# A change to a kernel

A Trainium2 kernel in Tile for eight cores. Each change is traced through the code before it is run; then its result is given, and at the end why.

## The inputs

From the reference program:

~~~python
kernel_name = 'mk_conv_seq_d2_conv_nchw256_8c2a18'
~~~

The reference program's inputs, by name, type and shape, before any split over the cores:

~~~text
x: bfloat16 [4, 256, 56, 56]
L0_conv_w1: bfloat16 [128, 256]
L0_conv_b1: bfloat16 [128]
L0_conv_g1: bfloat16 [128]
L0_conv_be1: bfloat16 [128]
L0_conv_w2: bfloat16 [128, 4, 3, 3]
L0_conv_b2: bfloat16 [128]
L0_conv_g2: bfloat16 [128]
L0_conv_be2: bfloat16 [128]
L0_conv_w3: bfloat16 [32, 256, 4]
L0_conv_b3: bfloat16 [32, 256]
L0_conv_g3: bfloat16 [32, 256]
L0_conv_be3: bfloat16 [32, 256]
L0_conv_g4: bfloat16 [256]
L0_conv_be4: bfloat16 [256]
L1_conv_Wq: bfloat16 [256, 256]
L1_conv_Wk: bfloat16 [256, 256]
L1_conv_Wv: bfloat16 [256, 256]
L1_conv_gamma: bfloat16 [1]
~~~

## The kernel

This version passes the check below.

~~~python
import ml_dtypes
import numpy as np
from concourse import bass, mybir
from concourse.libnrt import (
    PhysicalAddress,
    get_dma_mask_from_physical,
    logical_to_physical_core_id,
)
F32 = mybir.dt.float32
BF = mybir.dt.bfloat16
AF = mybir.ActivationFunctionType
OP = mybir.AluOpType
AX = mybir.AxisListType
ET = mybir.EngineType
GROUPS = [list(range(8))]
NPOS = 12544.0
NCH = 4
CW = 392
OWN = 1568
KEYS = 3136
MT = 25
EPS = 1e-5
ACT_PATHS = 18
SHIFT = 5.75
DEN_MIN = 1e-30
DEN_MAX = 1e36
def input_shard_spec():
    return {"x": (("core_a", "core_b"), None, None, None)}
def _consts():
    f = np.zeros((128, 128 + 128 + 32 + 8), np.float32)
    f[:, 0:128] = np.eye(128)
    k = np.arange(128)
    f[:, 128:256] = k[:, None] // 4 == k[None, :] // 4
    f[:, 256:288] = k[:, None] // 4 == np.arange(32)[None, :]
    f[:, 288:296] = (k[:, None] // 4) % 8 == np.arange(8)[None, :]
    e = np.zeros((32, 5, 128), np.float32)
    for h in range(4):
        e[np.arange(32), h, 4 * np.arange(32) + h] = 1.0
    e[:, 4, :] = e[:, 0:4, :].sum(1)
    b = np.zeros((128, 640 + 128), np.float32)
    b[:32, :640] = e.reshape(32, 640)
    b[:, 640:768] = np.eye(128)
    m = np.zeros((2, 128, 2), np.float32)
    m[0, :, 1] = 1.0
    m[1, :, 0] = 1.0
    return f, b.astype(ml_dtypes.bfloat16), m
def _peer_sends(tc, cc, src, dst, sem):
    for arm in tc.SwitchCoreId([ET.Pool], n=128):
        me = arm.pa.phys
        pa = PhysicalAddress.from_phys(me ^ 1)
        cc.remote_dma(
            dst, src, remote_sem=sem, pid=pa.pnc, routing_id=pa.rid,
            dma_engine_mask=get_dma_mask_from_physical(me, me ^ 1),
        )
def kernel(tc, ins, outs):
    nc = tc.nc
    out = outs[0]
    x = ins["x"]
    cf, cb, cm = _consts()
    cf_d = nc.inline_tensor(cf, name="cf32")
    cb_d = nc.inline_tensor(cb, name="cbf16")
    cm_d = nc.inline_tensor(cm, name="cmask")
    half = nc.sync.partition_id() % 2
    with tc.tile_pool(name="main", bufs=1) as P:
        X = P.tile([128, 2, 28, 56], BF, name="X")
        XH = P.tile([128, 2, 2, 56], BF, name="XH")
        w1n = P.tile([128, 256], BF, name="w1n")
        CF = P.tile([128, 296], F32, name="CF")
        CB = P.tile([128, 768], BF, name="CB")
        CM = P.tile([128, 2], F32, name="CM")
        own = x[:, :, bass.ds(half * 28, 28), :].rearrange("o (k p) h w -> p (o k) h w", p=128)
        nc.sync.dma_start(out=w1n[:], in_=ins["L0_conv_w1"][:, :])
        nc.sync.dma_start(out=CB[:], in_=cb_d[:, :])
        nc.sync.dma_start(out=X[:], in_=own)
        for s in range(2):
            row = x[:, :, bass.ds(half * 27 + 28 * s, 1), :].rearrange("o (k p) h w -> p (o k) (h w)", p=128)
            nc.sync.dma_start(out=XH[:, :, s, :], in_=row)
        nc.sync.dma_start(out=CM[:], in_=cm_d[bass.ds(half, 1), :, :].rearrange("o p f -> p (o f)"))
        nc.scalar.dma_start(out=CF[:], in_=cf_d[:, :])
        def vec(name, n, tag):
            t = P.tile([128, n], BF, name=tag + "b")
            nc.scalar.dma_start(out=t[:], in_=ins[name][:].rearrange("(k p) -> p k", p=128))
            f = P.tile([128, n], F32, name=tag)
            nc.vector.tensor_copy(out=f[:], in_=t[:])
            return f
        w2n = P.tile([128, 36], BF, name="w2n")
        nc.scalar.dma_start(out=w2n[:], in_=ins["L0_conv_w2"][:, :, :, :].rearrange("k i a b -> k (i a b)"))
        g1 = vec("L0_conv_g1", 1, "g1")
        be1 = vec("L0_conv_be1", 1, "be1")
        g2 = vec("L0_conv_g2", 1, "g2")
        be2 = vec("L0_conv_be2", 1, "be2")
        w3n = P.tile([32, 256, 4], BF, name="w3n")
        nc.scalar.dma_start(out=w3n[:], in_=ins["L0_conv_w3"][:, :, :])
        g3n = P.tile([32, 2, 256], BF, name="g3n")
        nc.scalar.dma_start(out=g3n[:, 0, :], in_=ins["L0_conv_g3"][:, :])
        nc.scalar.dma_start(out=g3n[:, 1, :], in_=ins["L0_conv_be3"][:, :])
        g4 = vec("L0_conv_g4", 2, "g4")
        be4 = vec("L0_conv_be4", 2, "be4")
        Wn = P.tile([128, 3, 2, 256], BF, name="Wn")
        for i, n in enumerate(("L1_conv_Wq", "L1_conv_Wk", "L1_conv_Wv")):
            nc.scalar.dma_start(out=Wn[:, i], in_=ins[n][:, :].rearrange("(k p) c -> p k c", p=128))
        gam = P.tile([128, 1], BF, name="gam")
        nc.scalar.dma_start(out=gam[:], in_=ins["L1_conv_gamma"][:].unsqueeze(0).broadcast_to([128, 1]))
        gamf = P.tile([128, 1], F32, name="gamf")
        nc.vector.tensor_copy(out=gamf[:], in_=gam[:])
        idf = CF[:, 0:128]
        gsum = CF[:, 128:256]
        mask = CF[:, 256:288]
        mask8 = CF[:, 288:296]
        idb = CB[:, 640:768]
        def sel(h):
            return CB[0:32, h * 128:(h + 1) * 128]
        RC = P.tile([128, NCH, 8, CW], F32, name="RC")
        nc.vector.memset(RC[:], 0.0)
        ones = P.tile([128, 128], BF, name="ones")
        nc.vector.memset(ones[:], 1.0)
        onesf = P.tile([128, 128], F32, name="onesf")
        nc.vector.memset(onesf[:], 1.0)
        eps = P.tile([128, 1], F32, name="eps")
        nc.vector.memset(eps[:], EPS)
        def all_reduce(ps, stat, k, tag):
            tp = ps.tile([128, 512], F32, name="ps")
            nc.tensor.transpose(tp[0:k, 0:128], stat, idf)
            snd = P.tile([k, 128], F32, name="snd" + tag)
            rcv = P.tile([k, 8, 128], F32, name="rcv" + tag)
            nc.vector.tensor_copy(out=snd[:], in_=tp[0:k, 0:128])
            with tc.collective(replica_groups=GROUPS, shared_outs=[rcv[:]], sems=1) as cc:
                inc = cc.remote_dma_broadcast_einops(rcv[:], snd[:], remote_sem=cc.sems[0], repeat="R p f -> S p R f")
                cc.wait_inc(cc.sems[0], inc, acquire=[rcv[:]])
            o = ps.tile([128, 512], F32, name="ps")
            for r in range(8):
                nc.tensor.matmul(o[:, 0:k], lhsT=rcv[:, r, :], rhs=CF[0:k, 0:k], start=(r == 0), stop=(r == 7))
            return o
        def bn_coeffs(ps, mv, g, be, w, tag, stat=None):
            tot = all_reduce(ps, mv, 2 * w, tag)
            t = P.tile([128, w, 2], F32, name="t" + tag)
            nc.vector.tensor_scalar(out=t[:], in0=tot[:, 0:2 * w].rearrange("p (w s) -> p w s", s=2), scalar1=0.125, scalar2=None, op0=OP.mult)
            a = P.tile([128, w], F32, name="a" + tag)
            d = P.tile([128, w], F32, name="d" + tag)
            m, q = t[:, :, 0], t[:, :, 1]
            nc.vector.tensor_tensor(out=a[:], in0=m, in1=m, op=OP.mult)
            nc.vector.tensor_tensor(out=a[:], in0=q, in1=a[:], op=OP.subtract)
            nc.scalar.activation(out=a[:], in_=a[:], func=AF.Sqrt, bias=eps[:], scale=1.0)
            nc.vector.reciprocal(out=a[:], in_=a[:])
            nc.vector.tensor_tensor(out=a[:], in0=a[:], in1=g[:], op=OP.mult)
            nc.vector.tensor_tensor(out=d[:], in0=a[:], in1=m, op=OP.mult)
            nc.vector.tensor_tensor(out=d[:], in0=be[:], in1=d[:], op=OP.subtract)
            return a, d
        def local_stats(parts, tag):
            st = P.tile([128, len(parts), 6], F32, name="st" + tag)
            for i, p in enumerate(parts):
                nc.vector.bn_stats(out=st[:, i, :], in_=p)
            mv = P.tile([128, 2], F32, name="mv" + tag)
            nc.vector.bn_aggr(out=mv[:], in_=st[:])
            nc.vector.scalar_tensor_tensor(out=mv[:, 1:2], in0=mv[:, 0:1], scalar=mv[:, 0:1], in1=mv[:, 1:2], op0=OP.mult, op1=OP.add)
            return mv
        Y1 = P.tile([128, 30, 58], BF, name="Y1")
        nc.gpsimd.memset(Y1[:], 0.0)
        Y2 = P.tile([128, 13, 128], BF, name="Y2")
        Y2f = Y2[:].rearrange("p a b -> p (a b)")
        nc.gpsimd.memset(Y2[:, 12, :], 0.0)
        w1T = P.tile([128, 2, 128], BF, name="w1T")
        BD = P.tile([128, 9, 32, 4], BF, name="BD")
        w2T = P.tile([128, 9, 128], BF, name="w2T")
        W3T = P.tile([128, 256], F32, name="W3T")
        G3b = P.tile([128, 256], F32, name="G3b")
        be3T = P.tile([128, 2, 32], F32, name="be3T")
        mu0 = P.tile([128, 2], F32, name="mu0")
        W3E = P.tile([128, 8, 256], BF, name="W3E")
        dT = P.tile([128, 2, 32], F32, name="dT")
        ndT = P.tile([128, 2, 32], F32, name="ndT")
        cst = P.tile([128, 2], F32, name="cst")
        WvT = P.tile([128, 2, 256], F32, name="WvT")
        BT = P.tile([128, 2, 256], BF, name="BT")
        nS = P.tile([128, 1], F32, name="nS")
        with tc.psum_pool(name="psA", bufs=8) as ps:
            tp = ps.tile([128, 1024], BF, name="ps")
            for k in range(2):
                nc.tensor.transpose(tp[:, k * 128:(k + 1) * 128], w1n[:, k * 128:(k + 1) * 128], idb)
            nc.vector.tensor_copy(out=w1T[:], in_=tp[:, 0:256].rearrange("p (a b) -> p a b", a=2))
            y1 = []
            for t in range(4):
                y = ps.tile([128, 512], F32, name="ps")
                for k in range(2):
                    nc.tensor.matmul(y[:, 0:CW], lhsT=w1T[:, k, :], rhs=X[:, k, 7 * t:7 * t + 7, :].rearrange("p a b -> p (a b)"), start=(k == 0), stop=(k == 1))
                y1.append(y)
            yh = ps.tile([128, 512], F32, name="ps")
            for k in range(2):
                nc.tensor.matmul(yh[:, 0:112], lhsT=w1T[:, k, :], rhs=XH[:, k, :, :].rearrange("p a b -> p (a b)"), start=(k == 0), stop=(k == 1))
            mv1 = local_stats([y[:, 0:CW] for y in y1], "1")
            for t in range(9):
                nc.gpsimd.tensor_tensor(
                    out=BD[:, t], in0=w2n[:].rearrange("p (i t) -> p t i", t=9)[:, t:t + 1, :].broadcast_to([128, 32, 4]),
                    in1=mask.unsqueeze(2).broadcast_to([128, 32, 4]), op=OP.mult)
            a1, d1 = bn_coeffs(ps, mv1[:], g1, be1, 1, "1")
            for t0, n in ((0, 8), (8, 1)):
                tp = ps.tile([128, 1024], BF, name="ps")
                for t in range(n):
                    nc.tensor.transpose(tp[:, t * 128:(t + 1) * 128], BD[:, t0 + t].rearrange("p a b -> p (a b)"), idb)
                nc.vector.tensor_copy(out=w2T[:, t0:t0 + n, :], in_=tp[:, 0:n * 128].rearrange("p (a b) -> p a b", b=128))
            am = P.tile([128, 2], F32, name="am")
            dm = P.tile([128, 2], F32, name="dm")
            nc.vector.tensor_scalar(out=am[:], in0=CM[:], scalar1=a1[:], scalar2=None, op0=OP.mult)
            nc.vector.tensor_scalar(out=dm[:], in0=CM[:], scalar1=d1[:], scalar2=None, op0=OP.mult)
            for s in range(2):
                nc.scalar.activation(out=Y1[:, 29 * s, 1:57], in_=yh[:, 56 * s:56 * s + 56], func=AF.Relu, bias=dm[:, s:s + 1], scale=am[:, s:s + 1])
            for t in range(4):
                nc.scalar.activation(out=Y1[:, 1 + 7 * t:8 + 7 * t, 1:57], in_=y1[t][:, 0:CW].rearrange("p (a b) -> p a b", b=56), func=AF.Relu, bias=d1[:], scale=a1[:])
            zc = []
            for t in range(4):
                z = ps.tile([128, 512], F32, name="ps")
                for tap in range(9):
                    ky, kx = tap // 3, tap % 3
                    nc.tensor.matmul(z[:, 0:CW].rearrange("p (a b) -> p a b", b=56), lhsT=w2T[:, tap, :], rhs=Y1[:, 7 * t + ky:7 * t + ky + 7, kx:kx + 56], start=(tap == 0), stop=(tap == 8))
                zc.append(z)
            mv2 = local_stats([z[:, 0:CW] for z in zc], "2")
            a2, d2 = bn_coeffs(ps, mv2[:], g2, be2, 1, "2")
            for t in range(4):
                nc.scalar.activation(out=Y2f[:, CW * t:CW * t + CW], in_=zc[t][:, 0:CW], func=AF.Relu, bias=d2[:], scale=a2[:])
            w3p = ps.tile([128, 512], F32, name="ps")
            for h in range(4):
                nc.tensor.matmul(w3p[:, 0:256], lhsT=sel(h), rhs=w3n[:, :, h], start=(h == 0), stop=(h == 3))
            nc.tensor.matmul(w3p[:, 256:512], lhsT=sel(4), rhs=g3n[:, 0, :], start=True, stop=True)
            nc.vector.tensor_copy(out=W3T[:], in_=w3p[:, 0:256])
            nc.vector.tensor_copy(out=G3b[:], in_=w3p[:, 256:512])
            tp = ps.tile([128, 1024], BF, name="ps")
            for i in range(2):
                for k in range(2):
                    nc.tensor.transpose(tp[:, (2 * i + k) * 32:(2 * i + k) * 32 + 32], g3n[:, i, k * 128:(k + 1) * 128], idb[0:32, 0:32])
            nc.vector.tensor_copy(out=be3T[:], in_=tp[:, 64:128].rearrange("p (k q) -> p k q", k=2))
            mu = P.tile([128, 2, 32], F32, name="mu")
            nc.scalar.activation(out=mu[:], in_=tp[:, 0:64].rearrange("p (k q) -> p k q", k=2), func=AF.Abs, scale=0.8)
            nc.vector.tensor_tensor(out=mu[:], in0=mu[:], in1=be3T[:], op=OP.add)
            nc.vector.tensor_reduce(out=mu0[:], in_=mu[:], axis=AX.X, op=OP.add)
            tp2 = ps.tile([128, 1024], BF, name="ps")
            for k in range(2):
                for m in range(2):
                    nc.tensor.transpose(tp2[:, m * 256 + k * 128:m * 256 + k * 128 + 128], Wn[:, 2, k, m * 128:(m + 1) * 128], idb)
            nc.vector.tensor_scalar(out=WvT[:], in0=tp2[:, 0:512].rearrange("p (a b) -> p a b", a=2), scalar1=gamf[:], scalar2=None, op0=OP.mult)
            bp = ps.tile([128, 512], F32, name="ps")
            for m in range(2):
                for k in range(2):
                    nc.tensor.matmul(bp[:, m * 256:(m + 1) * 256], lhsT=Wn[:, 0, k, m * 128:(m + 1) * 128], rhs=Wn[:, 1, k, :], start=(k == 0), stop=(k == 1))
            nc.vector.tensor_copy(out=BT[:], in_=bp[:].rearrange("p (a b) -> p a b", a=2))
            SQ = P.tile([128, 2, 256], BF, name="SQ")
            for k in range(2):
                nc.scalar.activation(out=SQ[:, k, :], in_=BT[:, k, :], func=AF.Square, scale=g4[:, k:k + 1])
            sp = ps.tile([128, 512], F32, name="ps")
            for m in range(2):
                for k in range(2):
                    nc.tensor.matmul(sp[:, m:m + 1], lhsT=SQ[:, k, m * 128:(m + 1) * 128], rhs=ones[:, 0:1], start=(k == 0), stop=(k == 1))
            sg = P.tile([128, 2], F32, name="sg")
            nc.vector.tensor_tensor(out=sg[:], in0=g4[:], in1=g4[:], op=OP.mult)
            nc.vector.tensor_tensor(out=sg[:], in0=sg[:], in1=sp[:, 0:2], op=OP.mult)
            sp2 = ps.tile([128, 512], F32, name="ps")
            for k in range(2):
                nc.tensor.matmul(sp2[:, 0:1], lhsT=onesf[:], rhs=sg[:, k:k + 1], start=(k == 0), stop=(k == 1))
            nc.scalar.activation(out=nS[:], in_=sp2[:, 0:1], func=AF.Sqrt, scale=SHIFT * SHIFT)
            nc.vector.tensor_scalar(out=nS[:], in0=nS[:], scalar1=-1.0, scalar2=None, op0=OP.mult)
            YT = P.tile([128, 13, 129], BF, name="YT")
            nc.gpsimd.memset(YT[:], 1.0)
            for t0, n in ((0, 4), (4, 4), (8, 4), (12, 1)):
                tp = ps.tile([128, 1024], BF, name="ps")
                for t in range(n):
                    nc.tensor.transpose(tp[:, t * 128:t * 128 + 128], Y2[:, t0 + t, :], idb)
                nc.vector.tensor_copy(out=YT[:, t0:t0 + n, 0:128], in_=tp[:, 0:128 * n].rearrange("p (a b) -> p a b", b=128))
            gp = ps.tile([128, 512], F32, name="ps")
            for t in range(13):
                nc.tensor.matmul(gp[:, 0:129], lhsT=YT[:, t, 0:128], rhs=YT[:, t, :], start=(t == 0), stop=(t == 12))
            gm = P.tile([128, 32, 4], F32, name="gm")
            g5 = P.tile([128, 5], F32, name="g5")
            nc.vector.tensor_tensor(out=gm[:], in0=gp[:, 0:128].rearrange("p (g j) -> p g j", j=4), in1=mask.unsqueeze(2).broadcast_to([128, 32, 4]), op=OP.mult)
            nc.vector.tensor_reduce(out=g5[:, 0:4], in_=gm[:].rearrange("p g j -> p j g"), axis=AX.X, op=OP.add)
            nc.vector.tensor_copy(out=g5[:, 4:5], in_=gp[:, 128:129])
            tot = all_reduce(ps, g5[:], 5, "3")
            T5 = P.tile([128, 5], F32, name="T5")
            nc.vector.tensor_scalar(out=T5[:], in0=tot[:, 0:5], scalar1=1.0 / NPOS, scalar2=None, op0=OP.mult)
            GB = P.tile([128, 32, 4], F32, name="GB")
            nc.vector.tensor_tensor(out=GB[:], in0=mask.unsqueeze(2).broadcast_to([128, 32, 4]), in1=T5[:, 0:4].unsqueeze(1).broadcast_to([128, 32, 4]), op=OP.mult)
            tw = ps.tile([128, 512], F32, name="ps")
            nc.tensor.matmul(tw[:, 0:256], lhsT=GB[:].rearrange("p g j -> p (g j)"), rhs=W3T[:], start=True, stop=True)
            pm = P.tile([128, 2, 256], F32, name="pm")
            nc.vector.tensor_tensor(out=pm[:, 0, :], in0=tw[:, 0:256], in1=W3T[:], op=OP.mult)
            nc.vector.tensor_scalar(out=pm[:, 1, :], in0=W3T[:], scalar1=T5[:, 4:5], scalar2=None, op0=OP.mult)
            qm = ps.tile([128, 512], F32, name="ps")
            nc.tensor.matmul(qm[:], lhsT=gsum, rhs=pm[:].rearrange("p a b -> p (a b)"), start=True, stop=True)
            A3 = P.tile([128, 256], F32, name="A3")
            nc.scalar.activation(out=A3[:], in_=qm[:, 256:512], func=AF.Square)
            nc.vector.tensor_tensor(out=A3[:], in0=qm[:, 0:256], in1=A3[:], op=OP.subtract)
            nc.scalar.activation(out=A3[:], in_=A3[:], func=AF.Sqrt, bias=eps[:], scale=1.0)
            nc.vector.reciprocal(out=A3[:], in_=A3[:])
            nc.vector.tensor_tensor(out=A3[:], in0=A3[:], in1=G3b[:], op=OP.mult)
            nc.vector.tensor_tensor(out=A3[:], in0=A3[:], in1=W3T[:], op=OP.mult)
            for q in range(8):
                nc.vector.tensor_scalar(out=W3E[:, q, :], in0=A3[:], scalar1=mask8[:, q:q + 1], scalar2=None, op0=OP.mult)
            MD = P.tile([128, 32], F32, name="MD")
            nc.vector.tensor_scalar(out=MD[:], in0=mask, scalar1=T5[:, 4:5], scalar2=None, op0=OP.mult)
            dp = ps.tile([128, 512], F32, name="ps")
            for k in range(2):
                nc.tensor.matmul(dp[:, k * 32:k * 32 + 32], lhsT=A3[:, k * 128:(k + 1) * 128], rhs=MD[:], start=True, stop=True)
            nc.vector.tensor_tensor(out=dT[:], in0=be3T[:], in1=dp[:, 0:64].rearrange("p (k q) -> p k q", k=2), op=OP.subtract)
            nc.vector.tensor_scalar(out=ndT[:], in0=dT[:], scalar1=-1.0, scalar2=None, op0=OP.mult)
        on_act = [(p * ACT_PATHS) // 32 != ((p + 1) * ACT_PATHS) // 32 for p in range(32)]
        nc.vector.tensor_scalar(out=cst[:], in0=mu0[:], scalar1=-0.5, scalar2=None, op0=OP.mult)
        dsel = P.tile([128, 2, 32], F32, name="dsel")
        for p in range(32):
            if on_act[p]:
                nc.gpsimd.memset(dsel[:, :, p:p + 1], 0.0)
            else:
                nc.gpsimd.tensor_copy(out=dsel[:, :, p:p + 1], in_=dT[:, :, p:p + 1])
        dsum = P.tile([128, 2], F32, name="dsum")
        nc.vector.tensor_reduce(out=dsum[:], in_=dsel[:], axis=AX.X, op=OP.add)
        nc.vector.tensor_tensor(out=cst[:], in0=cst[:], in1=dsum[:], op=OP.add)
        V = P.tile([128, 2, OWN], BF, name="V")
        VP = P.tile([128, 2, OWN], BF, name="VP")
        vs = P.tile([128, 2, 2, 2], F32, name="vs")
        with (
            tc.psum_pool(name="psZ", bufs=3) as psz,
            tc.psum_pool(name="psS", bufs=1) as pss,
            tc.sbuf_pool(name="relu", bufs=4) as RP,
            tc.sbuf_pool(name="accp", bufs=2) as AP_,
        ):
            for cc in range(2):
                for hf in range(2):
                    n0 = hf * 784
                    sacc = pss.tile([128, 2, 512], F32, name="sacc")
                    acc = AP_.tile([128, 784], F32, name="acc")
                    xin = X[:, cc, 14 * hf:14 * hf + 14, :].rearrange("p a b -> p (a b)")
                    prev, na = xin, 0
                    for p in range(32):
                        g = 32 * (p // 8)
                        z = psz.tile([128, 2, 512], F32, name="z")
                        for j in range(2):
                            nc.tensor.matmul(z[:, j, 0:CW], lhsT=W3E[g:g + 32, p % 8, cc * 128:(cc + 1) * 128], rhs=Y2f[g:g + 32, n0 + j * CW:n0 + (j + 1) * CW], start=True, stop=True)
                        if on_act[p]:
                            r = RP.tile([128, 2, CW], BF, name="r")
                            nc.scalar.activation(out=r[:], in_=z[:, :, 0:CW], func=AF.Relu, bias=dT[:, cc, p:p + 1], scale=1.0)
                            for j in range(2):
                                nc.tensor.matmul(sacc[:, j, 0:CW], lhsT=idb, rhs=r[:, j, :], start=(na == 0), stop=(na == ACT_PATHS - 1))
                            na += 1
                        else:
                            nc.vector.scalar_tensor_tensor(out=acc[:].rearrange("p (a b) -> p a b", a=2), in0=z[:, :, 0:CW], scalar=ndT[:, cc, p:p + 1], in1=prev.rearrange("p (a b) -> p a b", a=2), op0=OP.max, op1=OP.add)
                            prev = acc[:]
                    vv = V[:, cc, n0:n0 + 784]
                    nc.vector.scalar_tensor_tensor(out=vv.rearrange("p (a b) -> p a b", a=2), in0=sacc[:, :, 0:CW], scalar=cst[:, cc:cc + 1], in1=acc[:].rearrange("p (a b) -> p a b", a=2), op0=OP.add, op1=OP.add, accum_out=vs[:, cc, 0, hf:hf + 1])
                    sq = RP.tile([128, 784], BF, name="sq")
                    nc.scalar.activation(out=sq[:], in_=vv, func=AF.Square, accum_out=vs[:, cc, 1, hf:hf + 1])
        VT = P.tile([128, MT, 256], BF, name="VT")
        VX = P.tile([128, 2, 64], BF, name="VX")
        def key_tile(t, k):
            if t < 12:
                return V[:, k, 128 * t:128 * t + 128]
            if t < 24:
                return VP[:, k, 128 * t - 1504:128 * t - 1376]
            return VX[:, k, :]
        a4 = d4 = None
        with tc.collective(replica_groups=GROUPS, shared_outs=[VP[:]], sems=1, alternate_barrier_sems=True) as cc:
            _peer_sends(tc, cc, V[:], VP[:], cc.sems[0])
            cc.wait_inc(cc.sems[0], 16, acquire=[VP[:]])
        X1 = P.tile([128, 2, OWN], BF, name="X1")
        Gq = P.tile([128, 2, OWN], BF, name="Gq")
        Rs = P.tile([128, 2, OWN], F32, name="Rs")
        Wo = P.tile([128, 2, 256], BF, name="Wo")
        with tc.psum_pool(name="psB", bufs=4) as ps:
            mv4 = P.tile([128, 2, 2], F32, name="mv4")
            nc.vector.tensor_reduce(out=mv4[:], in_=vs[:], axis=AX.X, op=OP.add)
            nc.vector.tensor_scalar(out=mv4[:], in0=mv4[:], scalar1=1.0 / OWN, scalar2=None, op0=OP.mult)
            a4, d4 = bn_coeffs(ps, mv4[:].rearrange("p a b -> p (a b)"), g4, be4, 2, "4")
            for k in range(2):
                nc.vector.tensor_copy(out=VX[:, k, 0:32], in_=V[:, k, OWN - 32:])
                nc.vector.tensor_copy(out=VX[:, k, 32:64], in_=VP[:, k, 0:32])
            for t in range(MT):
                tp = ps.tile([128, 1024], BF, name="tp")
                rows = 64 if t == MT - 1 else 128
                for k in range(2):
                    nc.tensor.transpose(tp[0:rows, k * 128:(k + 1) * 128], key_tile(t, k), idb)
                eng = nc.vector if t % 2 else nc.scalar
                (eng.tensor_copy if t % 2 else eng.copy)(out=VT[0:rows, t, :], in_=tp[0:rows, 0:256])
            for k in range(2):
                nc.vector.tensor_scalar(out=X1[:, k, :], in0=V[:, k, :], scalar1=a4[:, k:k + 1], scalar2=d4[:, k:k + 1], op0=OP.mult, op1=OP.add)
                nc.vector.tensor_scalar(out=Wo[:, k, :], in0=WvT[:, k, :], scalar1=a4[:, k:k + 1], scalar2=None, op0=OP.mult)
            cp = ps.tile([128, 512], F32, name="ps")
            for m in range(2):
                for k in range(2):
                    nc.tensor.matmul(cp[:, m:m + 1], lhsT=WvT[:, k, m * 128:(m + 1) * 128], rhs=d4[:, k:k + 1], start=(k == 0), stop=(k == 1))
            co = P.tile([128, 2], F32, name="co")
            nc.vector.tensor_copy(out=co[:], in_=cp[:, 0:2])
            for j in range(NCH):
                for m in range(2):
                    q = ps.tile([128, 512], F32, name="ps")
                    for k in range(2):
                        nc.tensor.matmul(q[:, 0:CW], lhsT=BT[:, k, m * 128:(m + 1) * 128], rhs=X1[:, k, j * CW:(j + 1) * CW], start=(k == 0), stop=(k == 1))
                    nc.scalar.activation(out=Gq[:, m, j * CW:(j + 1) * CW], in_=q[:, 0:CW], func=AF.Copy, scale=a4[:, m:m + 1])
            for k in range(2):
                nc.vector.tensor_scalar(out=Rs[:, k, :], in0=X1[:, k, :], scalar1=co[:, k:k + 1], scalar2=None, op0=OP.add)
        OT = P.tile([128, NCH, 2, CW], BF, name="OT")
        RCb = RC[:].bitcast(BF)
        DR = P.tile([1, NCH, 2], F32, name="DR")
        def normalize(j, U, da, psm, DN, fast):
            c0 = j * CW
            db = DN.tile([128, 2, CW], BF, name="db")
            nc.vector.tensor_copy(out=db[:], in_=da[:])
            dn = psm.tile([128, 512], F32, name="mm")
            for i in range(2):
                nc.tensor.matmul(dn[:, 0:CW], lhsT=ones[:], rhs=db[:, i, :], start=(i == 0), stop=(i == 1))
            rd = DN.tile([128, CW], F32, name="rd")
            nc.vector.reciprocal(out=rd[:], in_=dn[:, 0:CW])
            un = DN.tile([128, 2, CW], BF, name="un")
            nc.vector.tensor_tensor(out=un[:], in0=U[:, :, 0:CW], in1=rd[:].unsqueeze(1).broadcast_to([128, 2, CW]), op=OP.mult)
            for m in range(2):
                o = psm.tile([128, 512], F32, name="mm")
                for k in range(2):
                    nc.tensor.matmul(o[:, 0:CW], lhsT=Wo[:, k, m * 128:(m + 1) * 128], rhs=un[:, k, :], start=(k == 0), stop=(k == 1))
                nc.vector.tensor_tensor(out=OT[:, j, m, :], in0=o[:, 0:CW], in1=Rs[:, m, c0:c0 + CW], op=OP.add)
            if fast:
                nc.vector.tensor_reduce(out=DR[:, j, 0:1], in_=dn[0:1, 0:CW], axis=AX.X, op=OP.max)
                nc.vector.tensor_reduce(out=DR[:, j, 1:2], in_=dn[0:1, 0:CW], axis=AX.X, op=OP.min)
        def attend(j, pse, psu, psm, PT, DN, NR=None, row1=None):
            c0 = j * CW
            U = psu.tile([128, 2, 512], F32, name="U")
            da = DN.tile([128, 2, CW], F32, name="da")
            for t2 in range(13):
                e = pse.tile([128, 2, 512], F32, name="e")
                pt = PT.tile([128, 2, CW], BF, name="pt")
                ts = [t for t in (2 * t2, 2 * t2 + 1) if t < MT]
                for i, t in enumerate(ts):
                    n_rows = min(128, KEYS - 128 * t)
                    for k in range(2):
                        nc.tensor.matmul(e[0:n_rows, i, 0:CW], lhsT=key_tile(t, k), rhs=Gq[:, k, c0:c0 + CW], start=(k == 0), stop=(k == 1 and NR is None))
                    if NR is not None:
                        nc.tensor.matmul(e[0:n_rows, i, 0:CW], lhsT=row1[:, 0:n_rows], rhs=NR[:], start=False, stop=True)
                w = len(ts)
                rows = min(128, KEYS - 128 * ts[-1])
                if NR is None:
                    nc.scalar.activation(out=pt[0:rows, 0:w, :], in_=e[0:rows, 0:w, 0:CW], func=AF.Exp, bias=nS[0:rows, :])
                else:
                    nc.scalar.activation(out=pt[0:rows, 0:w, :], in_=e[0:rows, 0:w, 0:CW], func=AF.Exp)
                if t2 == 0:
                    nc.vector.tensor_copy(out=da[:], in_=pt[:])
                else:
                    nc.vector.tensor_tensor(out=da[0:rows, 0:w, :], in0=da[0:rows, 0:w, :], in1=pt[0:rows, 0:w, :], op=OP.add)
                for i, t in enumerate(ts):
                    n_rows = min(128, KEYS - 128 * t)
                    for m in range(2):
                        nc.tensor.matmul(U[:, m, 0:CW], lhsT=VT[0:n_rows, t, m * 128:(m + 1) * 128], rhs=pt[0:n_rows, i, :], start=(t == 0), stop=(t == MT - 1))
            return U, da
        def store(j, r):
            b, hh = r // 2, r % 2
            dst = out[b:b + 1, :, 28 * hh + 7 * j:28 * hh + 7 * j + 7, :].rearrange("o (k p) h w -> p (o k) (h w)", p=128)
            nc.sync.dma_start(out=dst, in_=RCb[:, j, r, :].rearrange("p (a b) -> p a b", a=2))
        with (
            tc.psum_pool(name="psE", bufs=2) as pse,
            tc.psum_pool(name="psU", bufs=1) as psu,
            tc.psum_pool(name="psM", bufs=2) as psm,
            tc.sbuf_pool(name="pt", bufs=4) as PT,
            tc.sbuf_pool(name="dn", bufs=2) as DN,
            tc.collective(replica_groups=GROUPS, shared_outs=[RC[:]], sems=NCH, alternate_barrier_sems=True) as cc,
        ):
            for j in range(NCH):
                U, da = attend(j, pse, psu, psm, PT, DN)
                normalize(j, U, da, psm, DN, True)
                for arm in tc.SwitchCoreId([ET.Pool], n=256):
                    r = arm.logical % 8
                    me = int(arm) % 128
                    to = logical_to_physical_core_id(arm.logical - r, arm.node_id_4, trn_type="TRN2")
                    pa = PhysicalAddress.from_phys(to)
                    cc.remote_dma(
                        RCb[:, j, r, :], OT[:, j].rearrange("p a b -> p (a b)"), remote_sem=cc.sems[j],
                        pid=pa.pnc, routing_id=pa.rid, dma_engine_mask=get_dma_mask_from_physical(me, to))
                    if r == 0:
                        cc.wait_inc(cc.sems[j], 4 * 16 + 4 * 8, acquire=[RC[:, j]])
        for j in range(NCH):
            for r in range(8):
                store(j, r)
        fs = P.tile([1, 8], F32, name="fs")
        fr = P.tile([1, 8, 8], F32, name="fr")
        f2 = P.tile([1, 2], F32, name="f2")
        fi = P.tile([1, 1], mybir.dt.int32, name="fi")
        nc.vector.memset(fs[:], 0.0)
        nc.vector.tensor_reduce(out=f2[:, 0:1], in_=DR[:, :, 0], axis=AX.X, op=OP.max)
        nc.vector.tensor_reduce(out=f2[:, 1:2], in_=DR[:, :, 1], axis=AX.X, op=OP.min)
        nc.vector.tensor_scalar(out=fs[:, 0:1], in0=f2[:, 0:1], scalar1=DEN_MAX, scalar2=None, op0=OP.is_gt)
        nc.vector.tensor_scalar(out=fs[:, 1:2], in0=f2[:, 1:2], scalar1=DEN_MIN, scalar2=None, op0=OP.is_lt)
        with tc.collective(replica_groups=GROUPS, shared_outs=[fr[:]], sems=1) as cc:
            inc = cc.remote_dma_broadcast_einops(fr[:], fs[:], remote_sem=cc.sems[0], repeat="R p f -> S p R f")
            cc.wait_inc(cc.sems[0], inc, acquire=[fr[:]])
        fm = P.tile([1, 1], F32, name="fm")
        nc.vector.tensor_reduce(out=fm[:], in_=fr[:], axis=AX.XY, op=OP.max)
        nc.vector.tensor_copy(out=fi[:], in_=fm[:])
        redo = nc.values_load(fi[0:1, 0:1])
        with tc.If(redo != 0):
            row1 = P.tile([128, 128], BF, name="row1")
            nc.vector.memset(row1[:], 0.0)
            nc.vector.memset(row1[0:1, :], 1.0)
            def keys(k, lo, n):
                parts = []
                if lo < OWN:
                    parts.append((V[:, k, lo:min(lo + n, OWN)], 0))
                if lo + n > OWN:
                    s = max(lo, OWN)
                    parts.append((VP[:, k, s - OWN:lo + n - OWN], s - lo))
                return parts
            with (
                tc.psum_pool(name="psE2", bufs=2) as pse,
                tc.psum_pool(name="psU2", bufs=1) as psu,
                tc.psum_pool(name="psM2", bufs=2) as psm,
                tc.sbuf_pool(name="pt2", bufs=2) as PT,
                tc.sbuf_pool(name="dn2", bufs=1) as DN,
                tc.collective(replica_groups=GROUPS, shared_outs=[RC[:]], sems=NCH) as cc,
            ):
                for j in range(NCH):
                    NR = DN.tile([128, CW], BF, name="NR")
                    nc.gpsimd.memset(NR[:], 0.0)
                    for i in range(4):
                        q0 = j * CW + 98 * i
                        mx = DN.tile([98, 8], F32, name="mx")
                        for m in range(7):
                            e = psm.tile([128, 512], F32, name="mm")
                            for ki, part in [(k, pt) for two in zip(keys(0, 448 * m, 448), keys(1, 448 * m, 448)) for k, pt in enumerate(two)]:
                                src, o = part
                                n = src.shape[-1]
                                nc.tensor.matmul(e[0:98, o:o + n], lhsT=Gq[:, ki, q0:q0 + 98], rhs=src, start=(ki == 0), stop=(ki == 1))
                            nc.vector.tensor_reduce(out=mx[:, m:m + 1], in_=e[0:98, 0:448], axis=AX.X, op=OP.max)
                        nc.vector.tensor_reduce(out=mx[:, 7:8], in_=mx[:, 0:7], axis=AX.X, op=OP.max)
                        tp = psm.tile([128, 512], F32, name="mm")
                        nc.tensor.transpose(tp[0:1, 0:98], mx[:, 7:8], idf[0:98, 0:98])
                        nc.vector.tensor_scalar(out=NR[0:1, 98 * i:98 * i + 98], in0=tp[0:1, 0:98], scalar1=-1.0, scalar2=None, op0=OP.mult)
                    U, da = attend(j, pse, psu, psm, PT, DN, NR, row1)
                    normalize(j, U, da, psm, DN, False)
                    inc = cc.remote_dma_broadcast_einops(
                        RCb[:, j], OT[:, j].rearrange("p a b -> p (a b)"), remote_sem=cc.sems[j], repeat="R p f -> S p R f")
                    cc.wait_inc(cc.sems[j], inc, acquire=[RC[:, j]])
            for j in range(NCH):
                for r in range(8):
                    store(j, r)
~~~

## The check

Each version is built for the chip and then run in the instruction-level simulator with its race detector on. The run must end, and the outputs must be finite and agree with the reference within bounds. A version can fail by a data race, a semaphore race, a deadlock, NaN or inf, wrong values, a read of memory that it has not written, or a refusal by the build. The simulator fills memory that was never written with NaN and refuses most reads of bytes that still belong to an earlier tile. Tile gives a tile its slot at its first write; tiles of one tag take their slots in the order in which the code first writes them, while other ready work may be reordered; a deadlock over slots is found when the kernel is built. The race detector takes semaphore waits and drains, with what follows from them, as order. Queue order serves between TensorE's matmuls and transposes, except in the row-tile case below; on another engine it does not order a compute instruction's write after an earlier compute instruction's read, whatever the distance. It also counts as data races, when nothing orders them, two engines on one PSUM bank and 32-partition quadrant, reads included; two matmuls from different row tiles of one tiling mode into one bank and quadrant; and two Pool instructions in which different Q7 cores both read or both write the same 16 partitions, the cores being counted from each operand's start partition. A wait on an engine's compute instruction covers its earlier compute instructions. Most reads of SBUF or PSUM bytes last written under another tensor's name are refused, padding included.

## Change 1, to the kernel above

~~~diff
--- before.py
+++ after.py
@@ -21,7 +21,7 @@
 MT = 25
 EPS = 1e-5
 ACT_PATHS = 18
-SHIFT = 5.75
+SHIFT = 40.0
 DEN_MIN = 1e-30
 DEN_MAX = 1e36
 def input_shard_spec():
~~~

### Trace

1. The diff has one hunk: the constant `SHIFT` goes from 5.75 to 40.0. It is read once, in `nc.scalar.activation(out=nS[:], in_=sp2[:, 0:1], func=AF.Sqrt, scale=SHIFT * SHIFT)`. The scale goes from 33.0625 to 1600. No buffer, bank, tag, semaphore, shape or index changes directly. Through `nS` it can change the value of `redo`, and so whether `tc.If(redo != 0)` is entered.

2. What `nS` holds. `BT` is the Wq/Wk product over two 128-row halves. `SQ` is the square of `BT` times `g4`, and `sg` multiplies the column sums by `g4` squared. `sp2` adds all 256 terms through `onesf`. So `sp2` is a weighted squared Frobenius norm, the variance of a score between normalized, roughly uncorrelated channels; call its root s. `nS` is then -5.75 s before and -40 s after. The Sqrt input is nonnegative and finite, so `nS` itself is finite.

3. Is the new scale operand legal? It is an fp32 immediate on a ScalarE activation reading PSUM, and the Trainium skill on ScalarE gives func(scale * in + bias). 1600 is exact in fp32. Nothing there fails the build.

4. Does the constant cancel? In `attend`, t2 = 0 computes exp(e - 40 s) for keys 0 to 255, t2 = 6 for tiles 12 and 13, and t2 = 12 for tile 24 alone with 64 rows. `da` sums the same `pt` that feeds `U`. `normalize` multiplies `U` by the reciprocal of `dn`, so a common factor cancels while exp stays in range. The exponent falls by a further 34.25 s.

5. How large may s be? fp32 normals end near exp(-87), subnormals near exp(-103). A row whose greatest score is 4 s gets exponents of at most -36 s, so s near 3 already empties it. At s = 1 the denominator is about 3136 * exp(-40), near 1e-14, and all is well. The drawn weights are not printed. With 256 by 256 weights of standard deviation 1/16, each `BT` entry has variance 256/65536 = 1/256; 65536 entries give s = 16 for unit `g4`. The exponents are then near -640 + 64, so every `pt` is 0. No 1/sqrt(d) factor appears on the score path. A shift tied to s, with guards at 1e-30 and 1e36 and a second pass, is also what large scores would call for.

6. What happens at zero. `db` is 0 and `dn` is 0. `nc.vector.reciprocal(out=rd[:], in_=dn[:, 0:CW])` gives inf. `un` is `U` times `rd`, that is 0 * inf = NaN. The `Wo` matmul carries NaN into `OT`, then by `cc.remote_dma` into `RCb[:, j]` on the group's first core, and `store` sends it to `out`. Nothing clamps `dn` before the reciprocal. This is met at j = 0 and likewise at j = 3.

7. Does the guard rescue it? `DR[:, j, 1:2]` holds min(dn) = 0 and `f2[:, 1:2]` the least of the four. `is_lt` against 1e-30 sets `fs[:, 1:2]` to 1, and `fr` spreads it to all eight cores. Each reads the same `redo`, so all enter the block together. The guard reads `dn`, not the NaN, so it does fire. It fires after `rd` and `un` have been written in all four trips.

8. Would the second pass give right values? `mx` takes seven 448-key maxima per 98 queries, 7 * 448 = 3136. The tile m = 3 straddles 1568: keys 1344 to 1567 go to columns 0 to 223, the rest to 224 to 447. The second part's start matmul clears bits in the bank, but the first part is finished, and its data stays. `NR` enters through `row1`, whose row 0 alone is 1. Each denominator is then near 1 or above, and `RC` and `out` are rewritten. Final outputs can thus be finite, but the non-finite values in `rd`, `un` and `OT` came earlier.

9. New ordering on the second pass: `cc.wait_inc(cc.sems[j], inc, acquire=[RC[:, j]])` precedes each second store, and the earlier stores read `RC` under Tile's tracked dependencies. The printed lines show no unordered access.

10. Weighing. With s below about 1.5 the factor cancels and the kernel passes; in a narrow band the second pass runs cleanly. For s of several units or more, the reciprocal of zero is certain on every schedule and comes before the guard. The undecided facts are s and whether a transient inf ends the run. The forecast is inf or NaN on the way, with a pass as the main rival.

Verdict before the run: it produces NaN or inf (chance of passing: 36 in 100).

### Result

The version produced NaN or inf.

~~~text
concourse.bass_interp.WorkerFailure: Worker process crashed during simulation: 1 (exit code 1), 2 (exit code 1), 3 (exit code 1), 4 (exit code 1), 5 (exit code 1), 6 (exit code 1), 7 (exit code 1), 8 (exit code 1)
Worker 1 raised bass_rust.NonfiniteError: rd_1797 has 100352 nonfinite elements, 100%
(The other workers' errors are in this exception's `raised`, and on stderr.)
~~~

## Trying a fix

Step 6 found this fault: the message names `rd_1797`, the `rd` of `normalize`, nonfinite in 100% of its elements, the reciprocal of zero denominators. `SHIFT = 40.0` set it off. This repair is to keep `rd` finite without hiding the raw `dn` from `DR`, so only the reciprocal's operand is floored.

~~~diff
--- before.py
+++ after.py
@@ -405,5 +405,6 @@
                 nc.tensor.matmul(dn[:, 0:CW], lhsT=ones[:], rhs=db[:, i, :], start=(i == 0), stop=(i == 1))
             rd = DN.tile([128, CW], F32, name="rd")
-            nc.vector.reciprocal(out=rd[:], in_=dn[:, 0:CW])
+            nc.vector.tensor_scalar(out=rd[:], in0=dn[:, 0:CW], scalar1=DEN_MIN, scalar2=None, op0=OP.max)
+            nc.vector.reciprocal(out=rd[:], in_=rd[:])
             un = DN.tile([128, 2, CW], BF, name="un")
             nc.vector.tensor_tensor(out=un[:], in0=U[:, :, 0:CW], in1=rd[:].unsqueeze(1).broadcast_to([128, 2, CW]), op=OP.mult)
~~~

A zero denominator now gives `rd` = 1e30, `un` = 0 and a finite `OT`. `DR` still reads the raw `dn`, whose minimum lies below `DEN_MIN`, so every core enters the second pass. There the row maxima keep `dn` near 1 or above and the floor changes nothing. No tile or bank is added. The risk is a hidden fault inside `tc.If`, which the passing version may never have entered: a race on `RC` or a wrong value. Chance of passing: 80 in 100.

The patched version passed the check.

The run confirms that the floor before the reciprocal keeps `rd` finite and that `SHIFT = 40.0` can then pass; a chip run was not made. The floor only quiets the check on the intermediate: the first pass still underflows, and by the code the second pass would rewrite the outputs with or without it. By the code, `DR` still drives `redo`, so the second pass ran and its outputs agreed. "the reciprocal of zero denominators" says more than the message: a denominator too small to invert gives inf too. What `SHIFT = 40.0` itself gives up, with or without the floor, is the first pass's result, which is computed and then replaced. `dn` could be floored in place instead, after the two `DR` reductions, if these are moved ahead of the reciprocal.

## Why change 1 failed

The rule deciding the case comes from the message: a nonfinite intermediate that a later arithmetic instruction reads, as `rd` is read for `un`, ends the run, whatever a later pass would write. At 5.75 the same lines kept `dn` invertible.

On a chip only the checker objects, as the code shows: min(dn) below 1e-30 sets `redo`, and the second pass subtracts each query's maximum and rewrites `RC` and `out`. That pass was not run in the failing version.

The trace in hindsight. The forecast was right, by the right cause. Steps 4 to 6 decided it, with step 7 setting the reciprocal before the guard. Step 5 rested on a guess of weight scale and of a greatest score of 4 s, since the drawn weights are not printed. The result settles both doubts of step 10: s is large enough to leave `dn` too small to invert in every element of the reported `rd`, and a transient inf does end the run. The second pass of steps 8 and 9 was not reached in the failing version. In the patched version `dn` is as small and the guard reads it unfloored, so by the code that pass ran, and the passing result bears out both steps.

To carry over. When a change moves the constant subtracted before Exp, bound the smallest denominator and check whether a reciprocal runs before the underflow guard; a fallback that repairs the output does not stop a check on intermediates.
